# Second-layer expert bias seeded into the PSUM output banks by ScalarE, in place of a selecting matmul on TensorE

A Trainium2 kernel in raw Bass, reviewed for correctness before it was run.

## The reference

~~~python
import numpy as np
import jax
import jax.numpy as jnp
def _softmax(x, axis=-1):
    return jax.nn.softmax(x, axis=axis)
def _gelu(x):
    return jax.nn.gelu(x, approximate=True)
def _silu(x):
    return jax.nn.silu(x)
def _sigmoid(x):
    return jax.nn.sigmoid(x)
def _layernorm(x, axis=-1, eps=1e-05):
    m = jnp.mean(x, axis=axis, keepdims=True)
    v = jnp.var(x, axis=axis, keepdims=True)
    return (x - m) / jnp.sqrt(v + eps)
def _scatter_add(tgt, idx, src, axis=0):
    return tgt.at[idx].add(src)
def _segment_sum(src, seg, n):
    return jax.ops.segment_sum(src, seg, n)
kernel_name = 'mk_prb_d1_jaxref_r8_dc11f1'
def setup_inputs(seed: int=0):
    np.random.seed(seed)
    _w = jnp.asarray
    def _L0_attn_setup():
        import jax, jax.numpy as jnp
        import numpy as np
        D_MODEL = 128
        SCALE = float(np.sqrt(D_MODEL))
        key = jax.random.key(seed)
        k1, k2, k3 = jax.random.split(key, 3)
        input_data = jax.random.normal(k1, (4, 256, D_MODEL), dtype=jnp.float32)
        qk = jax.random.normal(k2, (D_MODEL, D_MODEL), dtype=jnp.float32) / SCALE
        ov = jax.random.normal(k3, (D_MODEL, D_MODEL), dtype=jnp.float32) / SCALE
        return {'input_data': input_data, 'qk': qk, 'ov': ov}
    _L0_attn_in = _L0_attn_setup()
    def _L0_ffn_setup():
        import jax, jax.numpy as jnp
        import numpy as np
        B, S, D, F, E = (8, 128, 128, 512, 8)
        EPS = 1e-05
        key = jax.random.key(seed)
        ks = jax.random.split(key, 4)
        s = 0.02
        return {'input_features': jax.random.normal(ks[0], (B, S, D), jnp.float32), 'centroids': jax.random.normal(ks[1], (E, D), jnp.float32) * 0.1, 'ln_g': jnp.ones((E, D), jnp.float32), 'ln_b': jnp.zeros((E, D), jnp.float32), 'w1': jax.random.normal(ks[2], (E, D, F), jnp.float32) * s, 'b1': jnp.zeros((E, F), jnp.float32), 'w2': jax.random.normal(ks[3], (E, F, D), jnp.float32) * s, 'b2': jnp.zeros((E, D), jnp.float32)}
    _L0_ffn_in = _L0_ffn_setup()
    _d = {'L0_attn_input_data': _L0_attn_in['input_data'], 'L0_attn_qk': _L0_attn_in['qk'], 'L0_attn_ov': _L0_attn_in['ov'], 'L0_ffn_centroids': _L0_ffn_in['centroids'], 'L0_ffn_ln_g': _L0_ffn_in['ln_g'], 'L0_ffn_ln_b': _L0_ffn_in['ln_b'], 'L0_ffn_w1': _L0_ffn_in['w1'], 'L0_ffn_b1': _L0_ffn_in['b1'], 'L0_ffn_w2': _L0_ffn_in['w2'], 'L0_ffn_b2': _L0_ffn_in['b2']}
    _x0 = _d['L0_attn_input_data']
    _d['L0_attn_input_data'] = jax.random.normal(jax.random.fold_in(jax.random.key(seed), 1), (2, 2048, 128), dtype=_x0.dtype)
    del _x0
    return _d
def reference(L0_attn_input_data, L0_attn_qk, L0_attn_ov, L0_ffn_centroids, L0_ffn_ln_g, L0_ffn_ln_b, L0_ffn_w1, L0_ffn_b1, L0_ffn_w2, L0_ffn_b2):
    def _L0_attn_ref(input_data, qk, ov):
        import jax, jax.numpy as jnp
        import numpy as np
        D_MODEL = 128
        SCALE = float(np.sqrt(D_MODEL))
        S = input_data.shape[1]
        scores = jnp.einsum('bsd,de,bte->bst', input_data, qk, input_data) / SCALE
        causal = jnp.tril(jnp.ones((S, S), dtype=bool))
        scores = jnp.where(causal, scores, -jnp.inf)
        attn = jax.nn.softmax(scores, axis=-1)
        return jnp.einsum('bst,btd,de->bse', attn, input_data, ov)
    def _L0_ffn_ref(input_features, centroids, ln_g, ln_b, w1, b1, w2, b2):
        import jax, jax.numpy as jnp
        import numpy as np
        B, S, D, F, E = (8, 128, 128, 512, 8)
        EPS = 1e-05
        x = input_features.reshape(-1, D)
        aff = jax.lax.stop_gradient(x @ centroids.T)
        eid = jnp.argmax(aff, axis=-1)
        alpha = jax.nn.sigmoid(jnp.sum(x * centroids[eid], axis=-1, keepdims=True))
        mu = jnp.mean(x, axis=-1, keepdims=True)
        var = jnp.mean((x - mu) ** 2, axis=-1, keepdims=True)
        xn = (x - mu) * jax.lax.rsqrt(var + EPS)
        xln = xn * ln_g[eid] + ln_b[eid]
        onehot = jax.nn.one_hot(eid, E, dtype=x.dtype)
        ffn = jnp.zeros_like(x)
        for e in range(E):
            h = jax.nn.relu(xln @ w1[e] + b1[e])
            ffn = ffn + onehot[:, e:e + 1] * (h @ w2[e] + b2[e])
        out = x + alpha * ffn
        return out.reshape(input_features.shape)
    x = L0_attn_input_data
    xn = _layernorm(x, axis=-1)
    x = x + _L0_attn_ref(xn, L0_attn_qk, L0_attn_ov) + _L0_ffn_ref(xn, L0_ffn_centroids, L0_ffn_ln_g, L0_ffn_ln_b, L0_ffn_w1, L0_ffn_b1, L0_ffn_w2, L0_ffn_b2)
    return x
_drawn_inputs = setup_inputs
def setup_inputs(seed=0):
    import zlib
    import numpy as np
    out = dict(_drawn_inputs(seed))
    spreads = {'L0_ffn_ln_g': (1.0, 0.6),
     'L0_ffn_ln_b': (0.0, 2.0),
     'L0_ffn_b1': (0.0, 0.635),
     'L0_ffn_b2': (0.0, 0.1)}
    factors = {}
    for name, (base, spread) in spreads.items():
        noise = np.random.default_rng([zlib.crc32(name.encode()), seed]).standard_normal(out[name].shape)
        drawn = base * np.exp(spread * noise) if base else spread * noise
        out[name] = jnp.asarray(drawn.astype(out[name].dtype))
    for name, factor in factors.items():
        out[name] = (out[name] * factor).astype(out[name].dtype)
    return out
~~~

## The kernel before

This version passed the check below.

Parts that the change does not touch are left out, as marked.

~~~python
import concourse.bass as bass
from concourse import mybir
from contextlib import ExitStack
F32 = mybir.dt.float32
F16 = mybir.dt.float16
BF16 = mybir.dt.bfloat16
I32 = mybir.dt.int32
U8 = mybir.dt.uint8
U32 = mybir.dt.uint32
ALU = mybir.AluOpType
ACT = mybir.ActivationFunctionType
AX = mybir.AxisListType
P = 128
EPS = 1e-5
W_SCALE = 16.0
QK_SCALE = 64.0
SHIFT = 32.0
MASK = -1e30
def flat(ap):
    return ap.rearrange("p a b -> p (a b)")
GT = 4
BG = 4
STEP0 = [0, 4, 12, 24]
STEPS = 40
# ... lines 25 to 30 left out
ORDER = entries("""
# ... lines 32 to 39 left out
M.0.1.0.0 MR.0.1.0.0 RM.0.1 M.0.2.3.1 MR.0.2.3.1 X.0 M.0.2.1.1 MR.0.2.1.1 M.0.2.2.0 MR.0.2.2.0 X.1 X.2 M.0.2.1.0
MR.0.2.1.0 M.0.2.2.1 MR.0.2.2.1 W1l.5 X.3 M.0.2.3.2 MR.0.2.3.2 SH.0.1 R2 Ta.3 Ta.4 Ta.5 EX.4 EX.5 Ta.6 Ta.7 Qa.3 P.0
M.0.2.0.1 M.0.2.1.2 MR.0.2.0.1 P.1 MR.0.2.1.2 M.0.2.0.0 MR.0.2.0.0 X.4 X.5 M.0.2.0.2 MR.0.2.0.2 M.0.2.3.0 MR.0.2.3.0
R2n T.3 T.4 T.5 X.6 P.2 T.6 T.7 Tl.3 Tl.4 Tl.5 QT.0.0.0 Tl.6 Tl.7 Q.3 X.7 Ql.3 M.0.2.2.2 MR.0.2.2.2 RM.0.2 X.8 AFF.0
P.3 AFFr.0.1 M.0.3.1.0 MR.0.3.1.0 AFFr.0.2 M.0.3.3.1 MR.0.3.3.1 AFFr.0.3 M.0.3.2.0 CH.0 MR.0.3.2.0 QT.0.0.1 AFF.1 P.4
AFFr.1.1 M.0.3.1.1 MR.0.3.1.1 AFFr.1.2 P.5 AFFr.1.3 CH.1 P.6 M.0.3.0.3 MR.0.3.0.3 V.2 X.9 X.10 M.0.3.3.2 MR.0.3.3.2 P.7
X.11 CNT SIG SH.0.2 M.0.3.3.3 PL Sl.0 MR.0.3.3.3 QT.0.1.0 QT.0.1.1 P.8 X.12 P.9 P.10 P.11 M.0.3.0.1 MR.0.3.0.1
M.0.3.1.3 MR.0.3.1.3 X.13 X.14 X.15 X.16 X.17 P.12 M.0.3.2.2 MR.0.3.2.2 Sl.1 P.13 P.14 M.0.3.2.3 MR.0.3.2.3 M.0.3.0.2
MR.0.3.0.2 M.0.3.1.2 MR.0.3.1.2 P.15 M.0.3.3.0 MR.0.3.3.0 X.18 M.0.3.0.0 MR.0.3.0.0 P.16 M.0.3.2.1 Sl.2 MR.0.3.2.1 V.3
V.4 V.5 X.19 V.6 V.7 X.20 P.17 Q.4 P.18 P.19 W2.5 W2.6 PICK EX.6 EX.7 EX.8 EX.9 Vf.2 SGa Va.1 Sh.0 Va.2 SHa.0.2 EX.10
EX.11 EX.12 EX.13 EX.14 Sh.1 Sh.2 Sh.3 Sh.4 Sh.5 EX.15 EX.16 EX.17 Va.3 Va.4 Va.5 Va.6 Va.7 EX.18 EX.19 EX.20 Qa.4 Sh.6
Sh.7 EX.21 EX.22 EX.23 SHa.0.3 EH.24 EX.24 Qa.5 Qa.6 EH.25 EX.25 EH.26 EX.26 EH.27 EX.27 EH.28 EX.28 EH.29 EX.29
SHa.1.0 AE.6 EH.30 EX.30 EH.31 AE.7 EX.31 EH.32 EX.32 EH.33 EX.33 EH.34 EX.34 EH.35 EX.35 EH.36 EX.36 EH.37 EX.37 EH.38
EH.39 EX.38 EX.39 SHa.1.1 EH.40 EX.40 EH.41 EX.41 EH.42 EX.42 W1h.6 EH.43 EX.43 EH.44 EX.44 EH.45 EX.45 EH.46 Qa.7
EX.46 Vl.1 Vl.2 Vl.3 Vl.4 Vl.5 RM.0.3 Vl.6 Sl.3 Sl.4 BLK Sl.5 Vl.7 M.1.0.3.0 X.21 MR.1.0.3.0 Ql.4 X.22 REG X.23 SH.0.3
P.20 P.21 P.22 M.1.0.1.0 MR.1.0.1.0 P.23 M.1.0.0.0 MR.1.0.0.0 X.24 QT.0.2.0 QT.0.2.1 M.1.0.2.0 MR.1.0.2.0 XL.24 Ql.5
Ql.6 SC.0 SC.1 SC.2 SC.3 SC.4 SC.5 SC.6 SC.7 SC.8 SC.9 SC.10 SC.11 SC.12 SC.13 SC.14 SC.15 SC.16 SC.17 SC.18 SC.19
SC.20 SC.21 SC.22 SC.23 SC.24 SC.25 SC.26 SC.27 SC.28 SC.29 SC.30 SC.31 W2l.5 W2l.6 W2l.7 Q.5 Q.6 X.25 X.26 M.1.1.2.0
RM.1.0 XL.25 MR.1.1.2.0 X.27 X.28 M.1.1.1.0 M.1.1.0.1 MR.1.1.1.0 MR.1.1.0.1 P.24 PB.24 P.25 M.1.1.3.1 MR.1.1.3.1 X.29
M.1.1.1.1 PB.25 XL.26 XL.27 MR.1.1.1.1 M.1.1.3.0 MR.1.1.3.0 XL.28 Sl.6 P.26 PB.26 SH.1.0 P.27 PB.27 M.1.1.2.1 X.30
M.1.1.0.0 MR.1.1.0.0 XL.29 MR.1.1.2.1 XL.30 P.28 P.29 M.1.2.2.1 RM.1.1 MR.1.2.2.1 X.31 PB.28 PB.29 X.32 X.33 P.30 PB.30
M.1.2.0.2 X.34 M.1.2.3.1 P.31 P.32 PB.31 PB.32 XL.31 Sl.7 XL.32 XL.33 XL.34 MR.1.2.3.1 MR.1.2.0.2 M.1.2.1.0 X.35 P.33
PB.33 P.34 PB.34 XL.35 XL.36 XL.37 MR.1.2.1.0 X.36 X.37 M.1.2.3.0 MR.1.2.3.0 P.35 P.36 X.38 X.39 SH.1.1 PB.35 PB.36
XL.38 XL.39 P.37 M.1.2.1.2 MR.1.2.1.2 P.38 P.39 PB.37 M.1.2.2.0 X.40 MR.1.2.2.0 M.1.2.2.2 M.1.2.0.1 X.41 X.42 QT.0.3.0
MR.1.2.2.2 QT.0.3.1 PB.38 PB.39 X.43 W1.6 P.40 P.41 PB.40 PB.41 X.44 X.45 X.46 P.42 P.43 PB.42 PB.43 Q.7 M.1.2.0.0
M.1.2.1.1 X.47 XL.40 XL.41 MR.1.2.0.1 XL.42 XL.43 W1l.6 QT.1.0.0 QT.1.0.1 MR.1.2.0.0 XL.44 XL.45 Ql.7 XL.46 XL.47 P.44
P.45 PB.44 X.48 PB.45 P.46 P.47 M.1.2.3.2 MR.1.2.3.2 MR.1.2.1.1 RM.1.2 XL.48 XL.49 XL.50 PB.46 X.49 X.50 PB.47 W1.7
X.51 P.48 P.49 PB.48 M.1.3.1.3 M.1.3.0.1 EH.47 EX.47 EH.48 EX.48 EH.49 EH.50 EX.49 EX.50 W1h.7 EH.51 EX.51 W2.7 RE.0
RE.1 RE.2 YS.0 RE.3 RE.4 RE.5 YS.1 RE.6 RE.7 YS.2 RE.8 RE.9 YS.3 RE.10 RE.11 RE.12 YS.4 YS.5 RE.13 RE.14 RE.15 YS.6
RE.16 RE.17 YS.7 RE.18 RE.19 YS.8 RE.20 RE.21 RE.22 RE.23 YS.9 YS.10 RE.24 RE.25 RE.26 YS.11 RE.27 RE.28 RE.29 YS.12
YS.13 RE.30 YS.14 SHa.1.2 RE.31 RE.32 RE.33 RE.34 YS.15 RE.35 RE.36 RE.37 YS.16 RE.38 YS.17 W1l.7 XL.51 QT.1.1.0
QT.1.1.1 PB.49 P.50 P.51 PB.50 M.1.3.3.0 PB.51 HI.0 HI.1 HI.2 OUT.0 OUT.1 HI.3 OUT.2 HI.4 HI.5 LO.0 LO.1 LO.2
MR.1.3.0.1 LO.3 MR.1.3.3.0 MR.1.3.1.3 LO.4 LO.5 LO.6 LO.7 LO.8 LO.9 LO.10 OUT.3 HI.6 M.1.3.1.0 OUT.4 HI.7 OUT.5 HI.8
M.1.3.0.3 OUT.6 M.1.3.0.2 HI.9 OUT.7 HI.10 OUT.8 HI.11 OUT.9 HI.12 OUT.10 OUT.11 HI.13 MR.1.3.1.0 LO.11 MR.1.3.0.3
LO.12 LO.13 LO.14 LO.15 LO.16 LO.17 MR.1.3.0.2 OUT.12 HI.14 HI.15 OUT.13 M.1.3.3.3 HI.16 M.1.3.0.0 OUT.14 HI.17 OUT.15
OUT.16 HI.18 HI.19 LO.18 LO.19 LO.20 LO.21 MR.1.3.0.0 LO.22 MR.1.3.3.3 LO.23 LO.24 LO.25 LO.26 LO.27 LO.28 LO.29 LO.30
OUT.17 HI.20 OUT.18 OUT.19 HI.21 OUT.20 HI.22 HI.23 M.1.3.3.2 MR.1.3.3.2 OUT.21 HI.24 OUT.22 HI.25 OUT.23 HI.26 OUT.24
# ... lines 77 to 91 left out
BANKED = ("T", "Q", "V", "W1", "M", "SH", "AFF", "CNT")
def build(nc, x, qk, ov, cent, ln_g, ln_b, w1, b1, w2, b2, sorted_x, sorted_y, out):
    B, S, D = x.shape
    E, _, F = w1.shape
    assert D == P and B == 2 and S == BG * GT * P and E & (E - 1) == 0
    N = B * S
    NT = N // P
    GW = GT * P
    NG = N // GW
    BT = S // P
    FC = F // P
    FT = 2
    NS = NT + E - 1
    NP = (NS + FT - 1) // FT
    HB = 3
    R = 3
    RW = 3
    RW1 = 4
    BY_ACT = (2, 3, 5, 7)
    N_RN_DVE = 1
    X_FIRST, W_FIRST = 2, 4
    SCALE = float(D) ** -0.5
    N_EARLY = 9
    N_FILL = 6
    N_WARM = 24
    FULL = 3
    LOW_BY_TENSOR = 4
    N_CONST = N_EARLY + 6
    SLOTS = 32
    TURNED = 12
    TURNS = 4
    LANDINGS = 8
    SENT = 4
    DUMPS = 4
    CLEARS = 3
    APART = 3
    IDLE = 600
    KF = 6
    ROW = P + 2
    WEIGHT, TOKEN = P, P + 1
    Y_FIRST = (6, 7)
    LAST_ROWS = Y_FIRST + tuple(g for g in range(8) if g not in Y_FIRST)
    FST = KF // BG * STEPS + STEP0[KF % BG]
    x_t = x.rearrange("b (t p) d -> p (b t) d", p=P)
    out_t = out.rearrange("b (t p) d -> p (b t) d", p=P)
    with ExitStack() as ctx:
        def sb(name, shape, dt=F32):
            return ctx.enter_context(nc.sbuf_tensor(name, shape, dt))
        def sem(name):
            return ctx.enter_context(nc.semaphore(name))
# ... lines 142 to 150 left out
        v_hi = sb("v_hi", [P, NT, P + 2], F16)
        v_lo = sb("v_lo", [P, NT, P], F16)
        w1_raw = sb("w1_raw", [P, RW1, F])
        w2_raw = sb("w2_raw", [P, RW, F])
        b1_sb = sb("b1_sb", [2 * E, F])
        b1_hi = sb("b1_hi", [2 * E, F], F16)
        b1_hl = sb("b1_hl", [P, F], F16)
        lower_half = sb("lower_half", [P, 1])
        choice = sb("choice", [P, E])
        pick = sb("pick", [P, E, P], F16)
        pick_first = sb("pick_first", [P, E, P], F16)
        w1_hl = sb("w1_hl", [P, E, 2 * F], F16)
        w2_hl = sb("w2_hl", [P, E, 2 * F], F16)
        b2_sb = sb("b2_sb", [2 * E, P])
        b2_hi = sb("b2_hi", [2 * E, P], F16)
        b2_hl = sb("b2_hl", [P, P], F16)
        small = sb("small", [3 * 8, P])
        smallT = sb("smallT", [P, E])
        gainT = sb("gainT", [P, 2 * E])
        cent_hl = sb("cent_hl", [P, 2 * E], F16)
        qk_sb = sb("qk_sb", [P, P])
        ov_sb = sb("ov_sb", [P, P])
        ov_hi = sb("ov_hi", [P, P], F16)
        ov_lo = sb("ov_lo", [P, P], F16)
        U_sb = sb("U_sb", [P, P])
# ... lines 176 to 181 left out
        CT = sb("CT", [P, P])
# ... lines 183 to 230 left out
        psum = ctx.enter_context(nc.psum_tensor("psum", [P, 8, 512], F32))
# ... lines 232 to 245 left out
        s_token = sem("s_token")
        s_c1p = sem("s_c1p")
        s_c1 = sem("s_c1")
        s_ovhi = sem("s_ovhi")
        s_ov = sem("s_ov")
        s_c2p = sem("s_c2p")
        s_ghi = sem("s_ghi")
        s_fold = sem("s_fold")
        s_bhi = sem("s_bhi")
        s_pick = sem("s_pick")
        s_bhl = sem("s_bhl")
        s_A = sem("s_A")
        s_bn = sem("s_bn")
        s_ln = sem("s_ln")
        s_rs = sem("s_rs")
        s_newton = sem("s_newton")
        s_aggr = sem("s_aggr")
        s_var = sem("s_var")
        s_log = sem("s_log")
# ... lines 265 to 320 left out
        s_xs = [sem(f"s_xs{i}") for i in range(LANDINGS)]
        s_rhi = sem("s_rhi")
        s_rlo = sem("s_rlo")
        s_x2T = [sem(f"s_x2T{i}") for i in range(TURNS)]
        s_z = sem("s_z")
        s_hhi = sem("s_hhi")
        s_hlo = sem("s_hlo")
        s_y = sem("s_y")
        s_ysb = sem("s_ysb")
        s_yst = [sem(f"s_yst{i}") for i in range(DUMPS)]
        s_yin = [sem(f"s_yin{g}") for g in range(NG)]
        s_sum = sem("s_sum")
        s_weight = sem("s_weight")
        s_out = sem("s_out")
        s_idle = sem("s_idle")
        SCORE = (0, 1, 2)
        HIDDEN = (0, 1, 2)
        OUTPUT = (3, 4)
        EARLY = (3, 4)
# ... lines 340 to 354 left out
        BY_DVE = [g for g in range(NG) if g not in BY_ACT]
# ... lines 356 to 362 left out
        def freed(job):
# ... lines 364 to 374 left out
            return s, nth[(reader,) + args] + 1
        def normalised(g, tiles=GT):
            if g in BY_ACT:
                return s_xna, BY_ACT.index(g) * GT + tiles
            return s_xnv, BY_DVE.index(g) * GT + tiles
        def halves_of_values(g):
            return (s_vlop, g + 1) if g < FULL else (s_vlo, g - FULL + 1)
        def sums(b, g):
            late = b * BG + g - KF
            return (5, 6) if late >= 0 and late % 2 == 0 else (3, 4)
        sorted_rows = bass.AP(sorted_x.bitcast(F32).tensor, 0, [[ROW, NS * P], [1, ROW]])
        sorted_halves = bass.AP(sorted_x.tensor, 0, [[2 * ROW, NS * P], [1, 2 * P]])
        token_ys = sorted_y[0:N, :].rearrange("(t p) d -> p t d", p=P)
        x2T = flat(v_full[:]).bitcast(F16)[:, 0:2 * TURNED * P].rearrange("p (h c) -> p h c", h=2)
        w1_bytes, w2_bytes, pick_bytes = (flat(t[:]).bitcast(U8) for t in (w1_hl, w2_hl, pick))
        def expert_tiles(of_bytes, e, n):
            return [of_bytes[:, bass.ds(e * (n * 2 * P) + c * 2 * P, 2 * P)].bitcast(F16) for c in range(n)]
        LOADS = [(0,), (1,)] + [(k, k + 1) for k in range(2, NP, 2)]
        load_of = {k: i for i, pairs in enumerate(LOADS) for k in pairs}
        def tile(t, i):
            return t[:, i, :]
        def cols(t, g):
            return t[:, g * GW:(g + 1) * GW]
        def column(t):
            return t.rearrange("p t o -> p (t o)")
        def wait(eng, s, n):
            if n > 0:
                eng.wait_ge(s, n)
# ... lines 403 to 410 left out
        N_FULL = STEP0[FULL]
# ... lines 412 to 415 left out
        def _(sp):
            def load_x(g):
                sp.dma_start(x_sb[:, g * GT:(g + 1) * GT, :], x_t[:, g * GT:(g + 1) * GT, :]).then_inc(s_xin[g], 16)
            def load_w1(e):
                wait(sp, s_w1p, e - RW1 + 1)
# ... lines 421 to 425 left out
            def clear_rows(k):
                sp.wait_ge(s_zero, 1)
                sp.wait_ge(s_dump, 1)
                run, whole = DUMPS * P, NS // DUMPS
                if k < CLEARS:
                    first, end = k * whole // CLEARS, (k + 1) * whole // CLEARS
                    rows_ = bass.AP(sorted_rows.tensor, first * run * ROW, [[DUMPS * ROW, P], [run * ROW, end - first], [1, DUMPS * ROW]])
                    src = flat(zero[:]).bitcast(F32).unsqueeze(1).broadcast_to([P, end - first, DUMPS * ROW])
                    sp.dma_start(rows_, src).then_inc(s_zeroed, 16)
                else:
                    left = (NS - whole * DUMPS) * P // DUMPS
                    rows_ = bass.AP(sorted_rows.tensor, whole * run * ROW, [[DUMPS * ROW, left], [1, DUMPS * ROW]])
                    sp.dma_start(rows_, flat(zero[0:left]).bitcast(F32)).then_inc(s_zeroed, 16)
            def turn_rows(pairs):
                first, end = pairs[0] * FT, min(NS, (pairs[-1] + 1) * FT)
                wait(sp, s_z, end - TURNED)
                at = first % TURNED
                sp.dma_start_transpose(out=x2T[:, :, at * P:(at + end - first) * P], in_=sorted_halves[first * P:end * P, :]
                                       ).then_inc(s_x2T[load_of[pairs[0]] % TURNS], 16)
            def load_rows(pairs):
                first, end = pairs[0] * FT, min(NS, (pairs[-1] + 1) * FT)
                for t in range(max(0, first - SLOTS), end - SLOTS):
                    sp.wait_ge(s_yst[t % DUMPS], 16 * (t // DUMPS + 1))
                at = first % SLOTS
                sp.dma_start(xs[:, at:at + end - first, :],
                             sorted_rows[first * P:end * P, :].rearrange("(t p) d -> p t d", p=P)
                             ).then_inc(s_xs[load_of[pairs[0]] % LANDINGS], 16)
            for g in range(X_FIRST):
                load_x(g)
            for dst, src in ((b1_sb[0:E, :], b1), (b1_sb[E:2 * E, :], b1),
                             (b2_sb[0:E, :], b2), (b2_sb[E:2 * E, :], b2)):
                sp.dma_start(dst, src).then_inc(s_bias, 16)
            for e in range(W_FIRST):
                load_w1(e)
            for g in range(X_FIRST, NG):
                load_x(g)
            for e in range(W_FIRST, RW1):
                load_w1(e)
            for e in range(RW):
                load_w2(e)
            for job in ORDER:
                if job[0] == "W1" and job[1] + RW1 < E:
                    load_w1(job[1] + RW1)
                if job[0] == "W2l" and job[1] + RW < E:
                    load_w2(job[1] + RW)
                if job[0] == "Z":
                    clear_rows(job[1])
            for u in range(SENT):
                sp.wait_ge(s_sent[u], 16 * len(range(u, NT, SENT)))
            sp.wait_ge(s_pv, N_FULL)
            sp.wait_ge(s_vhi, FULL)
            sp.wait_ge(s_vlop, FULL)
            for pairs in LOADS:
                turn_rows(pairs)
                load_rows(pairs)
            for u in range(DUMPS):
                sp.wait_ge(s_yst[u], 16 * len(range(u, NS, DUMPS)))
            for g in LAST_ROWS:
                sp.dma_start(yg[:, g * GT:(g + 1) * GT, 0:P], token_ys[:, g * GT:(g + 1) * GT, :]).then_inc(s_yin[g], 16)
            for g in range(NG):
                if g in Y_FIRST:
                    continue
                sp.wait_ge(s_sum, nth["Y", g] + 1)
                sp.dma_start(out_t[:, g * GT:(g + 1) * GT, :], x_sb[:, g * GT:(g + 1) * GT, :]).then_inc(s_out, 16)
            for g in Y_FIRST:
                for f in range(2):
                    on = slice(g * GT + 2 * f, g * GT + 2 * f + 2)
                    sp.wait_ge(s_att, rows_done(1, g - BG, f))
                    sp.dma_start(out_t[:, on, :], x_sb[:, on, :]).then_inc(s_out, 16)
            sp.wait_ge(s_out, 16 * (NG + len(Y_FIRST)))
        @block.gpsimd
# ... lines 497 to 648 left out
        def _(v):
# ... lines 650 to 754 left out
            def reduce_unit(job):
# ... lines 756 to 761 left out
                if c == g:
                    at = i * (i + 1) // 2 * P
                    v.wait_ge(s_const, N_EARLY)
                    if b or g:
                        before = ("MR",) + ((b, g - 1) if g else (b - 1, BG - 1))
                        v.wait_ge(s_max, nth[before + (i, before[2])] + 1)
                    v.tensor_tensor_reduce(out=masked[:, at:at + w], in0=bank[bank_of[unit]][:, 0:w], in1=late_keys[:, GW - w:GW],
                                           op0=ALU.add, op1=ALU.max, scale=1.0, scalar=MASK,
                                           accum_out=row_max[:, i, c:c + 1]).then_inc(s_max, 1)
                else:
                    v.tensor_reduce(row_max[:, i, c:c + 1], bank[bank_of[unit]][:, 0:w], AX.X, ALU.max).then_inc(s_max, 1)
            def row_maxima(job):
                _, b, g = job
                v.wait_ge(s_max, units_done(b, g))
                v.wait_ge(s_fill, 4)
                wait(v, s_negT, nth[job])
                with nc.allow_low_precision("the shift is a row of 16-bit queries"):
                    v.tensor_reduce(max_col[:, :, 0], row_max[:, :, 0:g + 1], AX.X, ALU.max).then_inc(s_rm, 1)
            def weights_low(n):
                off, u = offset(n), n % R
                v.wait_ge(s_exp, n + 1)
                wait(v, s_pv, n + 1 - R)
                v.tensor_tensor(p_lo[:, u, off:GW], p_sb[:, u, off:GW], p_hi[:, u, off:GW],
                                ALU.subtract).then_inc(s_plo, 1)
            def quotients(job):
                _, b, g, f = job
# ... lines 788 to 797 left out
                for i in range(2):
                    dst = x_sb[:, k * GT + 2 * f + i, :]
                    ins = v.scalar_tensor_tensor(out=dst, in0=pair[:, i, 0:P], scalar=inv_den[:, 2 * f + i:2 * f + i + 1],
                                                 in1=dst, op0=ALU.mult, op1=ALU.add)
                ins.then_inc(s_att, 1)
            def add_rest(g):
                on = slice(g * GT, (g + 1) * GT)
                v.wait_ge(s_yin[g], 16)
                if g not in Y_FIRST:
                    v.wait_ge(s_att, 2 * (g + 1))
                v.wait_ge(s_base, g + 1)
                v.tensor_tensor(x_sb[:, on, :], x_sb[:, on, :], yg[:, on, 0:P], ALU.add).then_inc(s_sum, 1)
            def work(job):
# ... lines 811 to 817 left out
                if kind == "C1v":
                    v.wait_ge(s_ovhi, 1)
                    v.scalar_tensor_tensor(out=ov_lo[:], in0=bank[2][:, 0:P], scalar=QK_SCALE, in1=ov_hi[:],
                                           op0=ALU.mult, op1=ALU.subtract).then_inc(s_ov, 1)
                if kind == "C2v":
                    v.wait_ge(s_ghi, 2)
                    v.scalar_tensor_tensor(out=G_lo[:], in0=bank[3][:, 0:P], scalar=QK_SCALE, in1=G_hi[:],
                                           op0=ALU.mult, op1=ALU.subtract).then_inc(s_fold, 1)
                    v.scalar_tensor_tensor(out=cent_hl[:, E:2 * E], in0=bank[4][:, 0:E], scalar=QK_SCALE, in1=cent_hl[:, 0:E],
                                           op0=ALU.mult, op1=ALU.subtract).then_inc(s_fold, 1)
                if kind == "BIAS":
                    v.wait_ge(s_bhi, 2)
                    v.wait_ge(s_fill, 3)
                    v.scalar_tensor_tensor(out=b1_hl[0:2 * E, :], in0=b1_sb[:], scalar=W_SCALE, in1=b1_hi[:],
                                           op0=ALU.mult, op1=ALU.subtract).then_inc(s_bhl, 1)
                    v.scalar_tensor_tensor(out=b2_hl[0:2 * E, :], in0=b2_sb[:], scalar=W_SCALE, in1=b2_hi[:],
                                           op0=ALU.mult, op1=ALU.subtract).then_inc(s_bhl, 1)
                if kind == "Tl":
                    g = job[1]
                    v.wait_ge(s_khi, g + 1)
                    v.tensor_tensor(cols(kT_lo, g), bank[bank_of["T", g]][:], cols(kT_hi, g), ALU.subtract).then_inc(s_klo, 1)
                if kind == "Ql":
                    g = job[1]
                    v.wait_ge(s_qhi, g + 1)
                    v.scalar_tensor_tensor(out=cols(qT_lo, g), in0=bank[bank_of["Q", g]][:], scalar=1.0 / QK_SCALE,
                                           in1=cols(qT_hi, g), op0=ALU.mult, op1=ALU.subtract).then_inc(s_qlo, 1)
                if kind == "Vl" and job[1] >= FULL:
                    g = job[1]
                    on = slice(g * GT, (g + 1) * GT)
                    v.wait_ge(s_vhi, g + 1)
                    v.tensor_tensor(v_lo[:, on, :], bank[bank_of["V", g]][:].rearrange("p (t d) -> p t d", d=P),
                                    v_hi[:, on, 0:P], ALU.subtract).then_inc(s_vlo, 1)
                if kind == "W1l" and job[1] >= LOW_BY_TENSOR:
                    e = job[1]
                    v.wait_ge(s_w1hi, e + 1)
                    v.scalar_tensor_tensor(out=w1_hl[:, e, F:2 * F], in0=bank[bank_of["W1", e]][:], scalar=1.0 / W_SCALE,
                                           in1=w1_hl[:, e, 0:F], op0=ALU.mult, op1=ALU.subtract).then_inc(s_w1lv, 1)
                if kind == "Sl":
                    rows_low(job[1])
# ... lines 857 to 880 left out
            def rows_low(g):
                on = slice(g * GT, (g + 1) * GT)
                v.wait_ge(s_rhi, g + 1)
                v.tensor_tensor(xr[:, on, P:2 * P], xn[:, on, 0:P], xr[:, on, 0:P], ALU.subtract).then_inc(s_rlo, 1)
            def lows(k):
                v.wait_ge(s_hhi, k + 1)
                v.scalar_tensor_tensor(out=h_lo[:, k % HB, :], in0=bank[HIDDEN[k % HB]], scalar=0.0,
                                       in1=h_hi[:, k % HB, :], op0=ALU.max, op1=ALU.subtract).then_inc(s_hlo, 1)
            v.memset(zero[:], 0.0).then_inc(s_zero, 1)
            v.memset(pick_first[:], 0.0).then_inc(s_fill, 1)
            v.memset(xn[:, :, 0:1], 1.0).then_inc(s_one, 1)
            v.memset(b1_hl[:], 0.0).then_inc(s_fill, 1)
            v.memset(b2_hl[:], 0.0).then_inc(s_fill, 1)
            v.memset(max_col[:], 0.0).then_inc(s_fill, 1)
            v.memset(v_full[:, :, P:P + 1], QK_SCALE).then_inc(s_fill, 1)
            v.memset(v_hi[:, :, P:P + 1], QK_SCALE).then_inc(s_fill, 1)
            for job in ORDER:
                work(job)
        @block.scalar
        def _(a):
            a.preload_act_table_set("natural_log_exp_and_others")
            for dst, src in ((small[0:8, :], cent), (small[8:16, :], ln_g), (small[16:24, :], ln_b)):
                a.dma_start(dst, src).then_inc(s_small, 16)
            for dst, src in ((qk_sb[:], qk), (ov_sb[:], ov)):
                a.dma_start(dst, src).then_inc(s_win, 16)
            def exp_high(n):
                off, u = offset(n), n % R
                a.wait_ge(s_sc, n + 1)
                wait(a, s_pv, n + 1 - R)
                a.activation(p_hi[:, u, off:GW], bank[SCORE[n % R]][:, off:GW], ACT.Exp, scale=SCALE).then_inc(s_exph, 1)
            def exp_full(n):
                off, u = offset(n), n % R
                a.wait_ge(s_sc, n + 1)
                wait(a, s_pv, n + 1 - R)
                a.activation(p_sb[:, u, off:GW], bank[SCORE[n % R]][:, off:GW], ACT.Exp, scale=SCALE).then_inc(s_exp, 1)
            def work(job):
                kind = job[0]
# ... lines 918 to 925 left out
                if kind == "XA":
                    g = job[1]
                    of = next(s for s in lns if g in range(*s))
                    a.wait_ge(s_mr, s_mr_of[of])
                    for t in range(g * GT, (g + 1) * GT):
                        a.activation(xn[:, t, 1:P], x_sb[:, t, 1:P], ACT.Identity, bias=mr[:, t:t + 1],
                                     scale=r1[:, t:t + 1]).then_inc(s_xna, 1)
                if kind == "R2a":
                    a.wait_ge(s_var, 1)
                    a.activation(logs[:], ve[:], ACT.Ln, bias=eps[:]).then_inc(s_log, 1)
                    a.wait_ge(s_log, len(lns) + 1)
                    a.activation(r2[:], logs[:], ACT.Exp, scale=-0.5).then_inc(s_root, 1)
                if kind == "C0a":
                    a.wait_ge(s_c0p, 1)
                    a.activation(gainT[:], bank[0][:, E:3 * E], ACT.Copy, scale=W_SCALE * W_SCALE).then_inc(s_c0, 1)
                    a.activation(smallT[:], bank[0][:, 0:E], ACT.Copy).then_inc(s_c0, 1)
                if kind == "AE":
                    e = job[1]
                    if e == 0:
                        a.wait_ge(s_c0, 1)
                        a.activation(A_e[:, :, 0:1], gainT[:, E:2 * E].unsqueeze(2), ACT.Copy).then_inc(s_A, 1)
                    a.activation(A_e[:, e, 1:P], CT[:, 1:P], ACT.Copy, scale=gainT[:, e:e + 1]).then_inc(s_A, 1)
                if kind == "C1a":
                    a.wait_ge(s_c1p, 1)
                    a.activation(U_sb[:], bank[1][:, 0:P], ACT.Copy).then_inc(s_c1, 1)
                    a.activation(ov_hi[:], bank[2][:, 0:P], ACT.Copy, scale=QK_SCALE).then_inc(s_ovhi, 1)
                if kind == "C2a":
                    a.wait_ge(s_c2p, 1)
                    a.activation(G_hi[:], bank[3][:, 0:P], ACT.Copy, scale=QK_SCALE).then_inc(s_ghi, 1)
                    a.activation(cent_hl[:, 0:E], bank[4][:, 0:E], ACT.Copy, scale=QK_SCALE).then_inc(s_ghi, 1)
                if kind == "BIASa":
                    a.wait_ge(s_bias, 16 * 4)
                    a.wait_ge(s_const, 3)
                    a.activation(b1_hi[:], b1_sb[:], ACT.Copy, scale=lower_half[0:2 * E, :]).then_inc(s_bhi, 1)
                    a.activation(b2_hi[:], b2_sb[:], ACT.Copy, scale=lower_half[0:2 * E, :]).then_inc(s_bhi, 1)
                if kind == "PICK":
                    a.wait_ge(s_const, 3)
                    a.activation(pick[:], choice[:].unsqueeze(2).broadcast_to([P, E, P]), ACT.Copy,
                                 scale=W_SCALE).then_inc(s_pick, 1)
                if kind == "Ta":
                    g = job[1]
                    a.wait_ge(s_tp, g + 1)
                    a.activation(cols(kT_hi, g), bank[bank_of["T", g]][:], ACT.Copy).then_inc(s_khi, 1)
                if kind == "Qa":
                    g = job[1]
                    a.wait_ge(s_qp, g + 1)
                    a.activation(cols(qT_hi, g), bank[bank_of["Q", g]][:], ACT.Copy, scale=1.0 / QK_SCALE).then_inc(s_qhi, 1)
                if kind == "Vf":
                    g = job[1]
                    a.wait_ge(s_vp, g + 1)
                    a.activation(v_full[:, g * GT:(g + 1) * GT, 0:P],
                                 bank[bank_of["V", g]][:].rearrange("p (t d) -> p t d", d=P), ACT.Copy).then_inc(s_vfull, 1)
                if kind == "Va":
                    g = job[1]
                    on = slice(g * GT, (g + 1) * GT)
                    if g < FULL:
                        a.wait_ge(s_vfull, g + 1)
                        a.activation(v_hi[:, on, 0:P], v_full[:, on, 0:P], ACT.Copy).then_inc(s_vhi, 1)
                    else:
                        a.wait_ge(s_vp, g + 1)
                        a.activation(v_hi[:, on, 0:P], bank[bank_of["V", g]][:].rearrange("p (t d) -> p t d", d=P),
                                     ACT.Copy).then_inc(s_vhi, 1)
                if kind == "W1h":
                    e = job[1]
                    a.wait_ge(s_w1p, e + 1)
                    a.activation(w1_hl[:, e, 0:F], bank[bank_of["W1", e]][:], ACT.Copy, scale=1.0 / W_SCALE).then_inc(s_w1hi, 1)
                if kind == "W1l" and job[1] < LOW_BY_TENSOR:
                    e = job[1]
                    a.wait_ge(s_w1s, e + 1)
                    a.activation(w1_hl[:, e, F:2 * F], bank[bank_of["W1", e]][:], ACT.Copy, scale=1.0 / W_SCALE).then_inc(s_w1lo, 1)
                if kind == "W2":
                    e, u = job[1], job[1] % RW
                    a.wait_ge(s_w2l[u], 16 * (e // RW + 1))
                    a.activation(w2_raw[:, u, :], w2_raw[:, u, :], ACT.Copy, scale=W_SCALE).then_inc(s_w2s, 1)
                    a.wait_ge(s_w2s, e + 1)
                    a.activation(w2_hl[:, e, 0:F], w2_raw[:, u, :], ACT.Copy).then_inc(s_w2hi, 1)
                if kind == "SHa":
                    _, b, g = job
# ... lines 1004 to 1006 left out
                    a.activation(qT_hi[0:1, k * GW:(k + 1) * GW], bank[bank_of["SH", b, g]][0:1, :], ACT.Copy,
                                 bias=SHIFT, scale=1.0 / W_SCALE).then_inc(s_shift, 1)
                if kind == "EH":
                    exp_high(job[1])
                if kind == "EX":
                    exp_full(job[1])
                if kind == "Sh":
                    rows_high(job[1])
                if kind == "RE":
                    highs(job[1])
                if kind == "YS":
                    rows(job[1], job[1] % 2)
                if kind == "SGa":
                    a.wait_ge(s_choose, 8)
                    a.activation(eneg[:], amax[:], ACT.Exp, scale=-1.0 / QK_SCALE).then_inc(s_eneg, 1)
            def rows_high(g):
                on = slice(g * GT, (g + 1) * GT)
                a.wait_ge(s_scaled, g + 1)
                a.activation(xr[:, on, 0:P], xn[:, on, 0:P], ACT.Copy).then_inc(s_rhi, 1)
            def highs(k):
                a.wait_ge(s_z, k + 1)
                a.activation(h_hi[:, k % HB, :], bank[HIDDEN[k % HB]], ACT.Relu).then_inc(s_hhi, 1)
            def rows(k, u):
                tiles = min(FT, NS - k * FT)
                a.wait_ge(s_y, k + 1)
                a.wait_ge(s_xs[load_of[k] % LANDINGS], 16 * (load_of[k] // LANDINGS + 1))
                t = k * FT % SLOTS
                for i in range(tiles):
                    ins = a.activation(xs[:, t + i, 0:P], bank[OUTPUT[u]][:, i * P:(i + 1) * P], ACT.Copy,
                                       scale=xs[:, t + i, WEIGHT:TOKEN])
                ins.then_inc(s_ysb, 1)
            for job in ORDER:
                work(job)
        @block.tensor
        def _(pe):
# ... lines 1042 to 1256 left out
            def hidden(k):
                if k == 0:
                    wait(pe, s_w1lo, LOW_BY_TENSOR)
                    wait(pe, s_w1lv, E - LOW_BY_TENSOR)
                chunk = load_of[k // FT]
                pe.wait_ge(s_x2T[chunk % TURNS], 16 * (chunk // TURNS + 1))
# ... lines 1263 to 1274 left out
                    mm(dst, hi, x2T[:, 1, at], start=False, stop=False)
                    m = mm(dst, lo, x2T[:, 0, at], start=False, stop=True)
                m.then_inc(s_z, 1)
                if k % HB == 1:
                    load_experts(k + HB, min(HB, NS - HB - k))
            def output(k):
                u, t, h = k // FT % 2, k % FT, k % HB
                if k == 0:
                    pe.wait_ge(s_w2lo, E)
                    pe.wait_ge(s_pick, 1)
                    pe.wait_ge(s_bhl, 2)
                    pe.wait_ge(s_att, 2 * KF)
                if t == 0:
                    wait(pe, s_ysb, k // FT - 1)
                pe.wait_ge(s_hlo, k + 1)
                to = bank[OUTPUT[u]][:, t * P:(t + 1) * P]
                (biases,), w = expert_tiles(pick_bytes, expert[k], 1), expert_tiles(w2_bytes, expert[k], 2 * FC)
                pe.lower_ap(biases, for_matmul_weights=True)
                for ap in w:
                    pe.lower_ap(ap)
                mm(to, biases, b2_hl[:], start=(t == 0), stop=False, skip_group_check=True)
                for c in range(FC):
                    hi, lo = w[c], w[FC + c]
                    at = slice(c * P, (c + 1) * P)
                    mm(to, h_hi[:, h, at], hi, start=False, stop=False, skip_group_check=True)
                    mm(to, h_hi[:, h, at], lo, start=False, stop=False, skip_group_check=True)
                    m = mm(to, h_lo[:, h, at], hi, start=False, stop=(c == FC - 1), skip_group_check=True)
                if t == FT - 1 or k == NS - 1:
                    m.then_inc(s_y, 1)
            for job in ORDER:
                work(job)
_INS = ['L0_attn_input_data', 'L0_attn_qk', 'L0_attn_ov', 'L0_ffn_centroids', 'L0_ffn_ln_g', 'L0_ffn_ln_b',
        'L0_ffn_w1', 'L0_ffn_b1', 'L0_ffn_w2', 'L0_ffn_b2']
def kernel(**inputs):
# ... lines 1309 to 1314 left out
    for name in _INS:
        a = _np.ascontiguousarray(inputs[name])
        arrays[f"in_{name}"] = a
        args.append(nc.dram_tensor(f"in_{name}", a.shape, _mybir.dt.from_np(a.dtype), kind="ExternalInput").ap())
    B, S, D = inputs['L0_attn_input_data'].shape
    E = inputs['L0_ffn_w1'].shape[0]
    rows = B * S + (E - 1) * 256
    args.append(nc.dram_tensor("sorted_x", (rows, 2 * D), _mybir.dt.float16, kind="Internal").ap())
    args.append(nc.dram_tensor("sorted_y", (rows, D), _mybir.dt.float32, kind="Internal").ap())
    args.append(nc.dram_tensor("out", (B, S, D), _mybir.dt.float32, kind="ExternalOutput").ap())
# ... lines 1325 to 1328 left out
~~~

## The change

Each output tile used to open with an extra matmul that picked the expert's second bias from a two-row fp16 split. Now `b2` is broadcast to all partitions once as fp32. ScalarE loads the tile's expert number and writes `b2 * W_SCALE**2` into the output bank before TensorE accumulates onto it. This removes one matmul per tile, the `pick` table and the split of `b2`. The first two pairs of tiles are seeded by a new job `YI`, and each later pair right after the bank's previous result is read.

~~~diff
--- before.py
+++ after.py
@@ -45,9 +45,9 @@
 AFFr.1.1 M.0.3.1.1 MR.0.3.1.1 AFFr.1.2 P.5 AFFr.1.3 CH.1 P.6 M.0.3.0.3 MR.0.3.0.3 V.2 X.9 X.10 M.0.3.3.2 MR.0.3.3.2 P.7
 X.11 CNT SIG SH.0.2 M.0.3.3.3 PL Sl.0 MR.0.3.3.3 QT.0.1.0 QT.0.1.1 P.8 X.12 P.9 P.10 P.11 M.0.3.0.1 MR.0.3.0.1
 M.0.3.1.3 MR.0.3.1.3 X.13 X.14 X.15 X.16 X.17 P.12 M.0.3.2.2 MR.0.3.2.2 Sl.1 P.13 P.14 M.0.3.2.3 MR.0.3.2.3 M.0.3.0.2
 MR.0.3.0.2 M.0.3.1.2 MR.0.3.1.2 P.15 M.0.3.3.0 MR.0.3.3.0 X.18 M.0.3.0.0 MR.0.3.0.0 P.16 M.0.3.2.1 Sl.2 MR.0.3.2.1 V.3
-V.4 V.5 X.19 V.6 V.7 X.20 P.17 Q.4 P.18 P.19 W2.5 W2.6 PICK EX.6 EX.7 EX.8 EX.9 Vf.2 SGa Va.1 Sh.0 Va.2 SHa.0.2 EX.10
+V.4 V.5 X.19 V.6 V.7 X.20 P.17 Q.4 P.18 P.19 W2.5 W2.6 EX.6 EX.7 EX.8 EX.9 Vf.2 SGa Va.1 Sh.0 Va.2 SHa.0.2 EX.10
 EX.11 EX.12 EX.13 EX.14 Sh.1 Sh.2 Sh.3 Sh.4 Sh.5 EX.15 EX.16 EX.17 Va.3 Va.4 Va.5 Va.6 Va.7 EX.18 EX.19 EX.20 Qa.4 Sh.6
 Sh.7 EX.21 EX.22 EX.23 SHa.0.3 EH.24 EX.24 Qa.5 Qa.6 EH.25 EX.25 EH.26 EX.26 EH.27 EX.27 EH.28 EX.28 EH.29 EX.29
 SHa.1.0 AE.6 EH.30 EX.30 EH.31 AE.7 EX.31 EH.32 EX.32 EH.33 EX.33 EH.34 EX.34 EH.35 EX.35 EH.36 EX.36 EH.37 EX.37 EH.38
 EH.39 EX.38 EX.39 SHa.1.1 EH.40 EX.40 EH.41 EX.41 EH.42 EX.42 W1h.6 EH.43 EX.43 EH.44 EX.44 EH.45 EX.45 EH.46 Qa.7
@@ -63,9 +63,9 @@
 XL.38 XL.39 P.37 M.1.2.1.2 MR.1.2.1.2 P.38 P.39 PB.37 M.1.2.2.0 X.40 MR.1.2.2.0 M.1.2.2.2 M.1.2.0.1 X.41 X.42 QT.0.3.0
 MR.1.2.2.2 QT.0.3.1 PB.38 PB.39 X.43 W1.6 P.40 P.41 PB.40 PB.41 X.44 X.45 X.46 P.42 P.43 PB.42 PB.43 Q.7 M.1.2.0.0
 M.1.2.1.1 X.47 XL.40 XL.41 MR.1.2.0.1 XL.42 XL.43 W1l.6 QT.1.0.0 QT.1.0.1 MR.1.2.0.0 XL.44 XL.45 Ql.7 XL.46 XL.47 P.44
 P.45 PB.44 X.48 PB.45 P.46 P.47 M.1.2.3.2 MR.1.2.3.2 MR.1.2.1.1 RM.1.2 XL.48 XL.49 XL.50 PB.46 X.49 X.50 PB.47 W1.7
-X.51 P.48 P.49 PB.48 M.1.3.1.3 M.1.3.0.1 EH.47 EX.47 EH.48 EX.48 EH.49 EH.50 EX.49 EX.50 W1h.7 EH.51 EX.51 W2.7 RE.0
+X.51 P.48 P.49 PB.48 M.1.3.1.3 M.1.3.0.1 EH.47 EX.47 EH.48 EX.48 EH.49 EH.50 EX.49 EX.50 W1h.7 EH.51 EX.51 W2.7 YI RE.0
 RE.1 RE.2 YS.0 RE.3 RE.4 RE.5 YS.1 RE.6 RE.7 YS.2 RE.8 RE.9 YS.3 RE.10 RE.11 RE.12 YS.4 YS.5 RE.13 RE.14 RE.15 YS.6
 RE.16 RE.17 YS.7 RE.18 RE.19 YS.8 RE.20 RE.21 RE.22 RE.23 YS.9 YS.10 RE.24 RE.25 RE.26 YS.11 RE.27 RE.28 RE.29 YS.12
 YS.13 RE.30 YS.14 SHa.1.2 RE.31 RE.32 RE.33 RE.34 YS.15 RE.35 RE.36 RE.37 YS.16 RE.38 YS.17 W1l.7 XL.51 QT.1.1.0
 QT.1.1.1 PB.49 P.50 P.51 PB.50 M.1.3.3.0 PB.51 HI.0 HI.1 HI.2 OUT.0 OUT.1 HI.3 OUT.2 HI.4 HI.5 LO.0 LO.1 LO.2
@@ -111,9 +111,9 @@
     N_RN_DVE = 1
     X_FIRST, W_FIRST = 2, 4
     SCALE = float(D) ** -0.5
     N_EARLY = 9
-    N_FILL = 6
+    N_FILL = 5
     N_WARM = 24
     FULL = 3
     LOW_BY_TENSOR = 4
     N_CONST = N_EARLY + 6
@@ -156,15 +156,12 @@
         b1_hi = sb("b1_hi", [2 * E, F], F16)
         b1_hl = sb("b1_hl", [P, F], F16)
         lower_half = sb("lower_half", [P, 1])
         choice = sb("choice", [P, E])
-        pick = sb("pick", [P, E, P], F16)
         pick_first = sb("pick_first", [P, E, P], F16)
         w1_hl = sb("w1_hl", [P, E, 2 * F], F16)
         w2_hl = sb("w2_hl", [P, E, 2 * F], F16)
-        b2_sb = sb("b2_sb", [2 * E, P])
-        b2_hi = sb("b2_hi", [2 * E, P], F16)
-        b2_hl = sb("b2_hl", [P, P], F16)
+        b2_all = sb("b2_all", [P, E * P])
         small = sb("small", [3 * 8, P])
         smallT = sb("smallT", [P, E])
         gainT = sb("gainT", [P, 2 * E])
         cent_hl = sb("cent_hl", [P, 2 * E], F16)
@@ -251,9 +248,9 @@
         s_c2p = sem("s_c2p")
         s_ghi = sem("s_ghi")
         s_fold = sem("s_fold")
         s_bhi = sem("s_bhi")
-        s_pick = sem("s_pick")
+        s_b2 = sem("s_b2")
         s_bhl = sem("s_bhl")
         s_A = sem("s_A")
         s_bn = sem("s_bn")
         s_ln = sem("s_ln")
@@ -326,8 +323,9 @@
         s_hhi = sem("s_hhi")
         s_hlo = sem("s_hlo")
         s_y = sem("s_y")
         s_ysb = sem("s_ysb")
+        s_biased = sem("s_biased")
         s_yst = [sem(f"s_yst{i}") for i in range(DUMPS)]
         s_yin = [sem(f"s_yin{g}") for g in range(NG)]
         s_sum = sem("s_sum")
         s_weight = sem("s_weight")
@@ -385,9 +383,9 @@
         sorted_rows = bass.AP(sorted_x.bitcast(F32).tensor, 0, [[ROW, NS * P], [1, ROW]])
         sorted_halves = bass.AP(sorted_x.tensor, 0, [[2 * ROW, NS * P], [1, 2 * P]])
         token_ys = sorted_y[0:N, :].rearrange("(t p) d -> p t d", p=P)
         x2T = flat(v_full[:]).bitcast(F16)[:, 0:2 * TURNED * P].rearrange("p (h c) -> p h c", h=2)
-        w1_bytes, w2_bytes, pick_bytes = (flat(t[:]).bitcast(U8) for t in (w1_hl, w2_hl, pick))
+        w1_bytes, w2_bytes = (flat(t[:]).bitcast(U8) for t in (w1_hl, w2_hl))
         def expert_tiles(of_bytes, e, n):
             return [of_bytes[:, bass.ds(e * (n * 2 * P) + c * 2 * P, 2 * P)].bitcast(F16) for c in range(n)]
         LOADS = [(0,), (1,)] + [(k, k + 1) for k in range(2, NP, 2)]
         load_of = {k: i for i, pairs in enumerate(LOADS) for k in pairs}
@@ -451,10 +449,9 @@
                              sorted_rows[first * P:end * P, :].rearrange("(t p) d -> p t d", p=P)
                              ).then_inc(s_xs[load_of[pairs[0]] % LANDINGS], 16)
             for g in range(X_FIRST):
                 load_x(g)
-            for dst, src in ((b1_sb[0:E, :], b1), (b1_sb[E:2 * E, :], b1),
-                             (b2_sb[0:E, :], b2), (b2_sb[E:2 * E, :], b2)):
+            for dst, src in ((b1_sb[0:E, :], b1), (b1_sb[E:2 * E, :], b1)):
                 sp.dma_start(dst, src).then_inc(s_bias, 16)
             for e in range(W_FIRST):
                 load_w1(e)
             for g in range(X_FIRST, NG):
@@ -462,8 +459,9 @@
             for e in range(W_FIRST, RW1):
                 load_w1(e)
             for e in range(RW):
                 load_w2(e)
+            sp.dma_start(b2_all[:], bass.AP(b2.tensor, 0, [[0, P], [1, E * P]])).then_inc(s_b2, 16)
             for job in ORDER:
                 if job[0] == "W1" and job[1] + RW1 < E:
                     load_w1(job[1] + RW1)
                 if job[0] == "W2l" and job[1] + RW < E:
@@ -772,9 +770,9 @@
                     v.tensor_reduce(row_max[:, i, c:c + 1], bank[bank_of[unit]][:, 0:w], AX.X, ALU.max).then_inc(s_max, 1)
             def row_maxima(job):
                 _, b, g = job
                 v.wait_ge(s_max, units_done(b, g))
-                v.wait_ge(s_fill, 4)
+                v.wait_ge(s_fill, 3)
                 wait(v, s_negT, nth[job])
                 with nc.allow_low_precision("the shift is a row of 16-bit queries"):
                     v.tensor_reduce(max_col[:, :, 0], row_max[:, :, 0:g + 1], AX.X, ALU.max).then_inc(s_rm, 1)
             def weights_low(n):
@@ -825,13 +823,11 @@
                                            op0=ALU.mult, op1=ALU.subtract).then_inc(s_fold, 1)
                     v.scalar_tensor_tensor(out=cent_hl[:, E:2 * E], in0=bank[4][:, 0:E], scalar=QK_SCALE, in1=cent_hl[:, 0:E],
                                            op0=ALU.mult, op1=ALU.subtract).then_inc(s_fold, 1)
                 if kind == "BIAS":
-                    v.wait_ge(s_bhi, 2)
-                    v.wait_ge(s_fill, 3)
+                    v.wait_ge(s_bhi, 1)
+                    v.wait_ge(s_fill, 2)
                     v.scalar_tensor_tensor(out=b1_hl[0:2 * E, :], in0=b1_sb[:], scalar=W_SCALE, in1=b1_hi[:],
-                                           op0=ALU.mult, op1=ALU.subtract).then_inc(s_bhl, 1)
-                    v.scalar_tensor_tensor(out=b2_hl[0:2 * E, :], in0=b2_sb[:], scalar=W_SCALE, in1=b2_hi[:],
                                            op0=ALU.mult, op1=ALU.subtract).then_inc(s_bhl, 1)
                 if kind == "Tl":
                     g = job[1]
                     v.wait_ge(s_khi, g + 1)
@@ -889,9 +885,8 @@
             v.memset(zero[:], 0.0).then_inc(s_zero, 1)
             v.memset(pick_first[:], 0.0).then_inc(s_fill, 1)
             v.memset(xn[:, :, 0:1], 1.0).then_inc(s_one, 1)
             v.memset(b1_hl[:], 0.0).then_inc(s_fill, 1)
-            v.memset(b2_hl[:], 0.0).then_inc(s_fill, 1)
             v.memset(max_col[:], 0.0).then_inc(s_fill, 1)
             v.memset(v_full[:, :, P:P + 1], QK_SCALE).then_inc(s_fill, 1)
             v.memset(v_hi[:, :, P:P + 1], QK_SCALE).then_inc(s_fill, 1)
             for job in ORDER:
@@ -953,16 +948,11 @@
                     a.wait_ge(s_c2p, 1)
                     a.activation(G_hi[:], bank[3][:, 0:P], ACT.Copy, scale=QK_SCALE).then_inc(s_ghi, 1)
                     a.activation(cent_hl[:, 0:E], bank[4][:, 0:E], ACT.Copy, scale=QK_SCALE).then_inc(s_ghi, 1)
                 if kind == "BIASa":
-                    a.wait_ge(s_bias, 16 * 4)
+                    a.wait_ge(s_bias, 16 * 2)
                     a.wait_ge(s_const, 3)
                     a.activation(b1_hi[:], b1_sb[:], ACT.Copy, scale=lower_half[0:2 * E, :]).then_inc(s_bhi, 1)
-                    a.activation(b2_hi[:], b2_sb[:], ACT.Copy, scale=lower_half[0:2 * E, :]).then_inc(s_bhi, 1)
-                if kind == "PICK":
-                    a.wait_ge(s_const, 3)
-                    a.activation(pick[:], choice[:].unsqueeze(2).broadcast_to([P, E, P]), ACT.Copy,
-                                 scale=W_SCALE).then_inc(s_pick, 1)
                 if kind == "Ta":
                     g = job[1]
                     a.wait_ge(s_tp, g + 1)
                     a.activation(cols(kT_hi, g), bank[bank_of["T", g]][:], ACT.Copy).then_inc(s_khi, 1)
@@ -1013,13 +1003,38 @@
                 if kind == "Sh":
                     rows_high(job[1])
                 if kind == "RE":
                     highs(job[1])
+                if kind == "YI":
+                    a.wait_ge(s_tile_e, 1)
+                    a.wait_ge(s_b2, 16)
+                    load_experts()
+                    a.wait_ge(s_att, 2 * KF)
+                    second_biases(0)
+                    second_biases(1)
                 if kind == "YS":
                     rows(job[1], job[1] % 2)
+                    if job[1] + 2 < NP:
+                        second_biases(job[1] + 2)
                 if kind == "SGa":
                     a.wait_ge(s_choose, 8)
                     a.activation(eneg[:], amax[:], ACT.Exp, scale=-1.0 / QK_SCALE).then_inc(s_eneg, 1)
+            expert = []
+            def load_experts():
+                first = len(expert)
+                n = min(3 * FT, NS - first)
+                _, values_ = nc.values_load_multi_w_load_instructions(
+                    tile_e[0:1, first:first + n], engines=[mybir.EngineType.Activation], min_val=0, max_val=E - 1,
+                    skip_runtime_bounds_check_because="a count of at most E experts, less one")
+                expert.extend(values_)
+            def second_biases(k):
+                tiles = range(k * FT, min(NS, (k + 1) * FT))
+                if tiles[-1] >= len(expert):
+                    load_experts()
+                for t in tiles:
+                    ins = a.activation(bank[OUTPUT[k % 2]][:, t % FT * P:(t % FT + 1) * P], b2_all[:, bass.ds(expert[t] * P, P)],
+                                       ACT.Copy, scale=W_SCALE * W_SCALE)
+                ins.then_inc(s_biased, 1)
             def rows_high(g):
                 on = slice(g * GT, (g + 1) * GT)
                 a.wait_ge(s_scaled, g + 1)
                 a.activation(xr[:, on, 0:P], xn[:, on, 0:P], ACT.Copy).then_inc(s_rhi, 1)
@@ -1280,20 +1295,15 @@
             def output(k):
                 u, t, h = k // FT % 2, k % FT, k % HB
                 if k == 0:
                     pe.wait_ge(s_w2lo, E)
-                    pe.wait_ge(s_pick, 1)
-                    pe.wait_ge(s_bhl, 2)
-                    pe.wait_ge(s_att, 2 * KF)
                 if t == 0:
-                    wait(pe, s_ysb, k // FT - 1)
+                    pe.wait_ge(s_biased, k // FT + 1)
                 pe.wait_ge(s_hlo, k + 1)
                 to = bank[OUTPUT[u]][:, t * P:(t + 1) * P]
-                (biases,), w = expert_tiles(pick_bytes, expert[k], 1), expert_tiles(w2_bytes, expert[k], 2 * FC)
-                pe.lower_ap(biases, for_matmul_weights=True)
+                w = expert_tiles(w2_bytes, expert[k], 2 * FC)
                 for ap in w:
                     pe.lower_ap(ap)
-                mm(to, biases, b2_hl[:], start=(t == 0), stop=False, skip_group_check=True)
                 for c in range(FC):
                     hi, lo = w[c], w[FC + c]
                     at = slice(c * P, (c + 1) * P)
                     mm(to, h_hi[:, h, at], hi, start=False, stop=False, skip_group_check=True)
~~~

## The check

The check is the build for the chip, then a run in the instruction-level simulator with its race detector on. The run must end, and the outputs must be finite and agree with the reference within bounds. The ways it can end:

A. it passes
B. a data race: two accesses to the same memory (SBUF, PSUM or DRAM) that nothing orders, a PSUM bank conflict among them
C. a semaphore race: a wait that different increments can meet, or an increment or clear that is not ordered with a wait and can change what the wait sees
D. deadlock or hang: instructions wait on each other for ever, whether the build finds the cycle, the simulator stops, or the run times out
E. NaN or inf turns up in an output or on the way
F. wrong values: finite, but they differ from the reference by more than the check allows
G. a read of memory that was never written or still holds another tile's data, or an access out of bounds
H. the build refuses the kernel: no space, an operand or instruction that the hardware rules do not allow, or a check of the builder such as low-precision accumulation
I. the chip stops the program with an error

## The review, before the run

**PSUM seed and written-bits (riskiest).** Every matmul in `output` now has `start=False`, and ScalarE's seed does not touch the bits. The Trainium skill's PSUM page says such a matmul adds where the bit is set and overwrites where it is clear.
- From pair 2 on, columns 0:256 of banks 3 and 4 were written by the matmuls of pairs 0 and 1. No `start=True` comes between, so their bits stay set and the seed is kept.
- Pairs 0 and 1 depend on the last earlier use of those banks. That is attention group 5: `sums(1, 1)` has `late = -1`, hence (3, 4).
- Each bank then held two tiles read as `pair[:, i, 0:P]` plus a denominator column. Packed at P+1, they cover columns 0:258 and all 256 needed bits are set.
- At a stride of 256, columns 129:256 would be clear, and tiles 1 and 3 would lose their bias without any error. At a stride of P+2, one column would be lost.
- The layout line is not shown. Packed is the likeliest, but this place deserves the least trust.

**Order on banks 3 and 4.**
- DVE's reads of group 5 come first through `a.wait_ge(s_att, 2 * KF)`. The count is 12, and QT.1.1.1 is the twelfth increment.
- The seed reaches TensorE through `pe.wait_ge(s_biased, k // FT + 1)`.
- `second_biases(k+2)` follows `rows(k)` on ScalarE. `rows(k)` waited for `s_y >= k+1`, so TensorE has left that bank and is at most in the other one.
- The write after read on ScalarE is in program order in one strict FIFO, with reads and writes in the same column order.
- Two writes of the same seed region are ordered through `s_biased`, TensorE and `s_y`.
- Group 7 also uses (3, 4), but after the expert layer. All seed writes precede the last `YS`.

**Counts.**
- NS = 39 and NP = 20. `YI` gives 2 increments and YS.0 to YS.17 give 18, total 20. The last wait is 38 // 2 + 1 = 20.
- Pair 19 has one tile in `second_biases`, in `rows` and in `output`.
- Expert loads come in sixes at 0, 6, …, 30, then three at 36. Each load precedes its first use.
- `s_bias`: two DMAs, wait 32. `s_b2`: one DMA, wait 16.
- `s_fill` is now pick_first 1, b1_hl 2, max_col 3, v_full 4, v_hi 5. The waits 2, 3 and `N_FILL = 5` match.
- `s_bhi` and `s_bhl` now reach 1. The removed wait for 2 was the one for `b2_hl`.

**Deadlock.** ScalarE blocks in `YI` until QT.1.1.1.
- DVE reaches that job after W1l.7 and XL.51, whose inputs W1h.7 and EX.51 precede `YI`.
- TensorE issues P.51 and PB.51 before HI.0, so it needs no `RE` job for them.
- The new TensorE wait needs YS.(pair−2), exactly what the old `s_ysb` wait needed.

**Addresses and values.**
- `[[0, P], [1, E * P]]` copies the whole 8×128 table to each partition. `bass.ds(expert[t] * P, P)` selects row e.
- The old product was 16·16·b2, and the new scale is 256. It is a power of two, so fp32 stays exact.
- The PSUM write is fp32, a 4-byte dtype, as the hardware requires.
- `tile_e` is loaded after `s_tile_e`, on the engine that uses the values.

**Space.** `b2_all` takes 4096 bytes per partition. The removed `pick`, `b2_sb`, `b2_hi` and `b2_hl` give back 2048 + 512 + 256 + 256 = 3072. The net growth of 1 KiB falls in a kernel that looks nearly full, so a refusal is possible. The semaphore count grows by one.

Chances: A 62, B 4, C 2, D 4, E 1, F 18, G 1, H 7, I 1.

Forecast: A

## The result

The version failed with a data race.

~~~text
RaceCondition: Single-core race (core 0)
WRITE(psum) without proper synchronization with prior op READ(psum) which is Activation instruction #207, but this WRITE is only synchronized with Activation instructions through #205.
Prior Instruction I-2371 : ACT Activation wait:S[s_xs0]>=16 out=[dt.float32@xn_set:[[4160, 128], [1, 128]]] in=[dt.float32@psum_set+1536:[[4096, 128], [1, 128]], 0, dt.float32@xn_set+128:[[4160, 128], [1, 1]], 0] func=ActivationFunctionType.Copy 
Current Instruction I-2379 : ACT Activation out=[dt.float32@psum_set+1536:[[4096, 128], [1, 128]]] in=[dt.float32@b2_all_set:R[Activation_tmp_2377][[1024, 128], [1, 128]], 0, 256, 0] func=ActivationFunctionType.Copy 
~~~

## The repair

A later version passed the same check. Against the failing version:

~~~diff
--- before.py
+++ after.py
@@ -1024,18 +1024,19 @@
                 n = min(3 * FT, NS - first)
                 _, values_ = nc.values_load_multi_w_load_instructions(
                     tile_e[0:1, first:first + n], engines=[mybir.EngineType.Activation], min_val=0, max_val=E - 1,
                     skip_runtime_bounds_check_because="a count of at most E experts, less one")
                 expert.extend(values_)
             def second_biases(k):
                 tiles = range(k * FT, min(NS, (k + 1) * FT))
                 if tiles[-1] >= len(expert):
                     load_experts()
+                wait(a, s_ysb, k - 1)
                 for t in tiles:
                     ins = a.activation(bank[OUTPUT[k % 2]][:, t % FT * P:(t % FT + 1) * P], b2_all[:, bass.ds(expert[t] * P, P)],
                                        ACT.Copy, scale=W_SCALE * W_SCALE)
                 ins.then_inc(s_biased, 1)
             def rows_high(g):
                 on = slice(g * GT, (g + 1) * GT)
                 a.wait_ge(s_scaled, g + 1)
                 a.activation(xr[:, on, 0:P], xn[:, on, 0:P], ACT.Copy).then_inc(s_rhi, 1)
             def highs(k):
~~~

## Why

The fault lies between two jobs that ScalarE runs back to back. `YS` calls `rows(job[1], job[1] % 2)`, which reads `bank[OUTPUT[u]]`. It then calls `second_biases(job[1] + 2)`, which writes the same bank. In the failing version nothing in `second_biases` waits for that read.

The message can be placed exactly.
- The prior instruction waits for `S[s_xs0]>=16`. In `rows` the wait is `s_xs[load_of[k] % LANDINGS]` for `16 * (load_of[k] // LANDINGS + 1)`, so only load 0 gives that value, and load 0 is pair 0.
- It reads `psum_set+1536`. At 512 fp32 per bank that is bank 3, column 0, or `OUTPUT[0]`. Its scale is at +128, the `WEIGHT` column of slot 0. It is therefore the first activation of `rows(0, 0)`.
- The current instruction writes the same 128 columns from `b2_all` with scale 256, which is `W_SCALE * W_SCALE`. It is the first activation of `second_biases(2)`, where t = 4 and `t % FT * P` is 0.
- It cannot be `second_biases(4)`. By then ScalarE has waited for TensorE's pair 2, which waited for `s_biased >= 3`, and that increment comes after #207.

The figure "through #205" also fits. ScalarE's newest knowledge of its own finished work comes through `a.wait_ge(s_y, k + 1)`. TensorE's `output(1)` waited for `s_hlo >= 2`, and DVE's `lows(1)` waited for `s_hhi >= 2`, which is RE.1. The order is `RE.0 RE.1 RE.2 YS.0`. If RE.1 is #205, RE.2 is #206 and the first activation of `rows(0, 0)` is #207. That read lies two past what is proved finished.

The version before had no such hole. The next writer of the bank was TensorE, and `wait(pe, s_ysb, k // FT - 1)` ordered it behind ScalarE's read. The change moved the first write to ScalarE and replaced that wait with `pe.wait_ge(s_biased, k // FT + 1)`. The new wait orders TensorE behind the seed, but nothing took over the duty of ordering the seed behind the read. The same hole recurs for each pair from 2 to 19, and the tool stopped at the first.

The repair is one line, `wait(a, s_ysb, k - 1)`. `rows(j, …)` raises `s_ysb` to j + 1 with its last activation. Waiting for k - 1 therefore means that `rows(k - 2, …)`, the last reader of that bank, has completed. For k = 2 the value is 1, and for k = 19 it is 18. For k = 0 and 1 the value is not positive and `wait` does nothing. That is right, because those banks are guarded by `a.wait_ge(s_att, 2 * KF)` in `YI`. The semaphore comes from ScalarE's own earlier instruction, so no cycle with another engine arises. The line adds the missing order and does not merely hide the pair from the detector.

The repair touches nothing else. The `b2_all` load, the expert-number loads, the new `s_fill`, `s_bhi` and `s_bias` counts, the space and the all-`start=False` accumulation onto the seed therefore have no part in the failure. They passed in the later version.

The evidence does not show whether the values would have been right without the wait, because the run stopped at the race.

## On a chip

Nothing shown settles whether the chip would give wrong numbers. The Trainium skill's page "ScalarE: Activation LUTs" says that back-to-back ACTIVATEs overlap by about 93 ns, so program order alone does not prove that the read has finished. The stale same-engine cases that the pages measure are reads after writes, though, and here a write follows a read with another 128-column activation between them.

## The review in hindsight

The review found the right pair of accesses and then closed it with the wrong argument: "The write after read on ScalarE is in program order in one strict FIFO, with reads and writes in the same column order." It assumed that issue order on one engine counts as completion order, and left B at 4.

The code itself argues against that. ScalarE waits on its own work in several places: `a.wait_ge(s_w2s, e + 1)` between the scaling of `w2_raw` and its copy, `a.wait_ge(s_vfull, g + 1)` before `v_hi`, and `a.wait_ge(s_log, len(lns) + 1)` before `r2`. DVE waits on its own `s_max` before it writes `masked` again. Such waits are a sign that queue order alone was not taken as enough on these two engines. They cover a read after a write or a write after a write, so they warn about the write after a read here but do not prove it.

The diff gave a second sign. It removes `wait(pe, s_ysb, k // FT - 1)`, the line that protected the bank against being written again. The review used that wait only to compare deadlock risk, and named no wait that now stood between the read that `s_ysb` reports and the next write.

Its main worry, the written-bits under the seed, did not come true: the later version passed with the same seeds.

## What to carry to other kernels

When a write to a shared buffer moves from one engine to the engine that last read it, the old cross-engine wait no longer orders that write behind the read. Check that a wait on the reader's completion semaphore, or a semaphore chain from it, now does. Do not accept "same engine, in order" by itself as an ordering of two ScalarE accesses: the race detector here did not count the read as finished, although the write came after it in the same queue. For each reused bank, name the wait that separates the last read from the next write, and check its count on the first and last trip.
